# A change to a kernel

A Trainium2 kernel in raw Bass. Each change is traced through the code before it is run; then its result is given, and at the end why.

## The inputs

From the reference program:

~~~python
kernel_name = 'mk_flamingo_gated_d4_seqx_r8_47ca67'
~~~

The reference program's inputs, by name, type and shape:

~~~text
x: float32 [64, 64, 256]
ctx_2048: float32 [64, 64, 256]
_lenS2: int32 [64]
g_xattn: float32 [4]
g_ffn: float32 [4]
L0_ffn_router_weight: float32 [16, 256]
L0_ffn_router_bias: float32 [16]
L0_ffn_gate_up_proj: float32 [16, 256, 512]
L0_ffn_gate_up_proj_bias: float32 [16, 512]
L0_ffn_down_proj: float32 [16, 256, 256]
L0_ffn_down_proj_bias: float32 [16, 256]
L1_ffn_w_gate_up: float32 [1408, 256]
L1_ffn_w_down: float32 [256, 704]
L1_ffn_norm_weight: float32 [256]
L2_xattn_context_lens: int32 [1]
L2_xattn_Wq: float32 [256, 256]
L2_xattn_bq: float32 [256]
L2_xattn_gq: float32 [256]
L2_xattn_Wk: float32 [256, 256]
L2_xattn_bk: float32 [256]
L2_xattn_gk: float32 [256]
L2_xattn_Wv: float32 [256, 256]
L2_xattn_bv: float32 [256]
L2_xattn_Wk_img: float32 [256, 256]
L2_xattn_bk_img: float32 [256]
L2_xattn_gk_img: float32 [256]
L2_xattn_Wv_img: float32 [256, 256]
L2_xattn_bv_img: float32 [256]
L2_xattn_Wo: float32 [256, 256]
L2_xattn_bo: float32 [256]
L2_ffn_w_router: float32 [256, 128]
L2_ffn_w_gate: float32 [256, 1024]
L2_ffn_w_up: float32 [256, 1024]
L2_ffn_w_down: float32 [128, 256]
L2_ffn_amplitudes: float32 [128, 8, 2]
L2_ffn_expert_scale: float32 [128]
L2_ffn_shared_w_gate: float32 [256, 256]
L2_ffn_shared_w_up: float32 [256, 256]
L2_ffn_shared_w_down: float32 [256, 256]
L3_xattn_w_q: float32 [256, 256]
L3_xattn_b_q: float32 [256]
L3_xattn_w_k: float32 [256, 256]
L3_xattn_b_k: float32 [256]
L3_xattn_w_v: float32 [256, 256]
L3_xattn_b_v: float32 [256]
L3_xattn_w_k_img: float32 [256, 256]
L3_xattn_b_k_img: float32 [256]
L3_xattn_w_v_img: float32 [256, 256]
L3_xattn_b_v_img: float32 [256]
L3_xattn_w_o: float32 [256, 256]
L3_xattn_b_o: float32 [256]
L3_xattn_g_q: float32 [256]
L3_xattn_g_k: float32 [256]
L3_xattn_g_k_img: float32 [256]
L3_ffn_Wg: float32 [256, 8]
L3_ffn_w1: float32 [8, 256, 1024]
L3_ffn_w2: float32 [8, 1024, 256]
~~~

## The kernel

This version passes the check below. Parts that the changes do not touch are left out, as marked.

~~~python
from contextlib import ExitStack
import concourse.bass as bass
from concourse import mybir
F32 = mybir.dt.float32
BF16 = mybir.dt.bfloat16
U32 = mybir.dt.uint32
I32 = mybir.dt.int32
ALU = mybir.AluOpType
ACT = mybir.ActivationFunctionType
AX_X = mybir.AxisListType.X
P = 128
BATCH, SEQ, DIM = 64, 64, 256
TILES = BATCH * SEQ // P
KC = DIM // P
# ... lines 15 to 47 left out
    def __init__(self, eng, sem, step=0, per=0, base=0):
        self.eng, self.sem, self.step, self.per, self.base, self.n = eng, sem, step, per, base, 0
# ... lines 50 to 55 left out
class Core:
    def __init__(self, nc, ctx):
        self.nc, self.ctx, self.sems, self.used = nc, ctx, ExitStack(), []
# ... lines 59 to 68 left out
        self.half = sb(ctx, "half", [P, 64], F32)
    def sb(self, ctx, name, shape, dt, side=None):
        return ctx.enter_context(self.nc.sbuf_tensor(name, shape, dt, side=side))
    def ps(self, ctx, name, shape, dt=F32):
        return ctx.enter_context(self.nc.psum_tensor(name, shape, dt))
    def sem(self, name):
        handle = self.sems.enter_context(self.nc.semaphore(name))
        self.used.append(handle.num)
        return handle
# ... lines 78 to 90 left out
def phase_front(core, x, ctx_tiles, g_xattn, g_ffn, ctxT_dram, q_pieces, k_pieces, n_pieces, pairs, slots):
# ... lines 92 to 99 left out
    gates_loaded, w_loaded, made, tanhed, ones_set = (core.sem("fr_" + k) for k in ("gl", "wl", "mk", "th", "on"))
# ... lines 101 to 109 left out
    with ExitStack() as ctx:
# ... lines 111 to 129 left out
        psS = core.ps(ctx, "fr_psS", [P, 512])
        psR = core.ps(ctx, "fr_psR", [P, 512])
        psN = core.ps(ctx, "fr_psN", [P, 4, 512])
        def group(g):
            return slice(g * G, (g + 1) * G)
# ... lines 135 to 137 left out
        with nc.Block() as block:
# ... lines 139 to 188 left out
            def _(pool):
# ... lines 190 to 193 left out
                pool.memset(core.half[:, :], -0.5).then_inc(made, 1)
# ... lines 195 to 208 left out
                for g in range(NG):
# ... lines 210 to 214 left out
                    pool.tensor_tensor(core.rstd[:, group(g)], vareps[:, group(g)], core.half[:, 0:G], ALU.pow).then_inc(powed, 1)
# ... lines 216 to 218 left out
            def _(pe):
                pe.wait_ge(made, 2)
                pe.wait_ge(sel_made, 5)
                for g in range(NG):
# ... lines 223 to 235 left out
                    for k in range(KC):
                        for t in range(G):
                            at = (k * G + t) * H
                            ins = pe.matmul(psS[:, at:at + H], sq[:, t, k * P:(k + 1) * P], heads[:, :], start=True, stop=True)
# ... lines 240 to 259 left out
            def _(act):
# ... lines 261 to 270 left out
                for g in range(NG):
# ... lines 272 to 288 left out
                    act.activation(nrm[:, :, :, :], psS[:, 0:KC * G * H].rearrange("p (k g h) -> p k g h", k=KC, g=G), ACT.Sqrt).then_inc(rooted, 1)
# ... lines 290 to 371 left out
    tiles = rows.rearrange("(t p) d -> p t d", p=P)
# ... lines 373 to 378 left out
def phase_norms(core, name):
    nc = core.nc
    stats_done, aggr_done, powed = core.sem(name + "_stats"), core.sem(name + "_aggr"), core.sem(name + "_pow")
    with ExitStack() as ctx:
        stats = core.sb(ctx, name + "_st", [P, TILES, 6], F32)
        vareps = core.sb(ctx, name + "_ve", [P, TILES], F32)
        with nc.Block() as block:
# ... lines 386 to 395 left out
            def _(pool):
                pool.wait_ge(aggr_done, TILES + 1)
                pool.tensor_tensor(core.rstd[:, :], vareps[:, :], core.half[:, 0:TILES], ALU.pow).then_inc(powed, 1)
                pool.wait_ge(powed, 1)
def phase_project(core, name, E, result, weight_rows=None, weight_cols=None, bias=None, yT_all=None, squares=None, prefetch=None):
# ... lines 401 to 497 left out
def phase_topk(core, name, E, K, lg_all, score_all, gate, kind, capacity=None):
    nc = core.nc
    T = TILES
    chain, found, exped, posed, ioted = (core.sem(name + n) for n in ("_ch", "_fd", "_ex", "_ps", "_io"))
    with ExitStack() as ctx:
# ... lines 503 to 513 left out
        if capacity is not None:
            mask = core.sb(ctx, name + "_mask", [P, T, E], F32)
# ... lines 516 to 520 left out
        with nc.Block() as block:
# ... lines 522 to 539 left out
            def _(pe):
                if capacity is not None:
                    pe.wait_ge(posed, 1)
                    pe.wait_ge(ioted, 4)
                    pe.matmul(psR[:, 0:T * E], before[:, :], mask[:, :, :], start=True, stop=True).then_inc(found, 1)
                    pe.matmul(psC[:, 0:T * E], ones[:, :], mask[:, :, :], start=True, stop=True).then_inc(found, 1)
            @block.vector
            def _(dve):
# ... lines 548 to 572 left out
                for k in range(K):
                    c.link(dve.tensor_tensor(hot[:, 0, :, :], io_b, per_tile(idxf[:, :, k], E), ALU.is_equal))
                    if capacity is not None:
                        if k == 0:
                            c.link(dve.tensor_copy(mask[:, :, :], hot[:, 0, :, :]))
                        else:
                            c.link(dve.tensor_tensor(mask[:, :, :], mask[:, :, :], hot[:, 0, :, :], ALU.add))
# ... lines 580 to 610 left out
def phase_split(core, name, src, pieces, l2norm):
# ... lines 612 to 619 left out
    made = core.sem(name + "_mk")
    n_store = PIECES
    with ExitStack() as ctx:
# ... lines 623 to 625 left out
        if l2norm:
# ... lines 627 to 631 left out
            psS = core.ps(ctx, name + "_psS", [P, 512])
            psT = core.ps(ctx, name + "_psT", [P, 512])
            psN = core.ps(ctx, name + "_psN", [P, G, DIM])
        with nc.Block() as block:
# ... lines 636 to 653 left out
            if l2norm:
# ... lines 655 to 667 left out
                def _(pe):
                    pe.wait_ge(made, 5)
                    @looped(pe, NG)
                    def _(i):
                        pe.wait_ge(squared, i + 1)
                        wait_count(pe, rooted, i)
                        for k in range(KC):
                            for g in range(G):
                                at = (k * G + g) * H
                                ins = pe.matmul(psS[:, at:at + H], sq[:, g, k * P:(k + 1) * P], heads[:, :], start=True, stop=True)
# ... lines 678 to 688 left out
            def _(act):
# ... lines 690 to 696 left out
                for i in range(-1, NG):
# ... lines 698 to 703 left out
                    if front:
                        act.wait_ge(summed, i + 2)
                        act.activation(nrm[:, :, :, :], psS[:, 0:KC * G * H].rearrange("p (k g h) -> p k g h", k=KC, g=G), ACT.Sqrt).then_inc(rooted, 1)
# ... lines 707 to 714 left out
            def _(dve):
                for i in range(-1, NG):
# ... lines 717 to 724 left out
                    elif ahead:
# ... lines 726 to 745 left out
def phase_context(core, ctx_tiles, ctxT_dram):
# ... lines 747 to 750 left out
    with ExitStack() as ctx:
# ... lines 752 to 754 left out
        with nc.Block() as block:
            @block.sync
            def _(sp):
                for g in range(TILES // G):
                    sp.dma_start(cx[:, g * G:(g + 1) * G, :], ctx_tiles[g * G:(g + 1) * G].rearrange("t p c -> p t c")).then_inc(loaded[g], 16)
                for g in range(TILES // G):
                    tiles = slice(g * G, (g + 1) * G)
# ... lines 762 to 780 left out
class Slots:
    TILES_EACH, BUFS = 2, 4
    LOADS = 4 * len(RUNS)
    def __init__(self, core, ctx, name, q_pieces, k_pieces, early, held_first=2):
        self.core, self.name, self.early, self.held_first = core, name, early, held_first
# ... lines 786 to 789 left out
    def hold(self, ctx, part, slots, side=None):
        for o in ("q", "k"):
            tensor = self.core.sb(ctx, f"{self.name}_{o}_{part}", [P, len(slots), HEADS, self.TILES_EACH, DIM], BF16, side=side)
            self.held[o] += [(tensor, m) for m in range(len(slots))]
    def of(self, operand, m):
        tensor, at = self.held[operand][m]
        return tensor[:, at, :, :, :]
    def load(self, eng, operand, s):
# ... lines 798 to 800 left out
        for b in range(2):
            at = HALF * b
            for run in RUNS:
                run_pieces = slice(0, run) if operand == "q" else slice(PIECES - run, PIECES)
# ... lines 805 to 807 left out
def phase_attend(core, name, slots, ctxT_dram, gate, scale, with_max, beside=None, prelude=None):
# ... lines 809 to 816 left out
    S_BANKS = 3 if with_max else 6
# ... lines 818 to 820 left out
    s_done = [core.sem(f"{n}_sd{b}") for b in range(2)]
# ... lines 822 to 825 left out
    exp_done, pv_done, out_done, gathered, v_laid, made, cleared, gated, inverted, scaled, added, ones_set = (
        core.sem(n + k) for k in ("_ex", "_pv", "_ov", "_ga", "_la", "_mk", "_cl", "_gt", "_iv", "_sc", "_ad", "_on"))
    with ExitStack() as ctx:
# ... lines 829 to 839 left out
        psS = core.ps(ctx, n + "_psS", [P, S_BANKS, 512])
        psV = core.ps(ctx, n + "_psV", [P, 2, DIM])
        psN = None if with_max else core.ps(ctx, n + "_psN", [P, 2, DIM])
        def rows(b, count):
            return slice(HALF * b, HALF * b + count)
        def at_tile(operand, partitions, t, h, columns=slice(0, DIM)):
# ... lines 846 to 861 left out
        with nc.Block() as block:
# ... lines 863 to 905 left out
            def _(sp):
# ... lines 907 to 912 left out
                def shift(t):
                    sp.wait_ge(shift_ready, t + 1)
                    for b in range(2):
                        for s in range(2):
                            row = HALF * b + SHIFT + s
                            sp.dma_start(at_tile("q", slice(row, row + 1), t, slice(0, HEADS)),
# ... lines 919 to 930 left out
                for t in range(TILES):
# ... lines 932 to 934 left out
                    if s < NS:
# ... lines 936 to 939 left out
                        elif with_max and t % 2:
# ... lines 941 to 947 left out
            def _(pe):
                def scores(t, h):
                    k = item(t, h)
                    if h == 0 and t % SLOT_TILES == 0:
                        s = t // SLOT_TILES
                        pe.wait_ge(qk_loaded[s % BUFS], 16 * LOADS * (s // BUFS + 1))
                    if k >= 2:
                        pe.wait_ge(ring_read, k - 1)
                    for f in range(2):
                        for b in range(2):
                            ins = pe.matmul(psM[:, k % 2, b, f * DIM:(f + 1) * DIM], at_tile("q", rows(b, ROWS), t, h, slice(f * P, (f + 1) * P)),
                                            at_tile("k", rows(b, ROWS), t, h), start=True, stop=True, tile_position=(HALF * b, 0))
                            if f == 1:
                                ins.then_inc(s_done[b], 1)
                def scores_t(t, h):
                    if h == 0:
                        if with_max:
                            pe.wait_ge(shift_loaded[t % 2], 64 * (t // 2 + 1))
                        elif t % SLOT_TILES == 0:
# ... lines 967 to 971 left out
                    for k in range(KC):
                        for b in range(2):
                            ins = pe.matmul(psS[:, (first + b) % S_BANKS, k * DIM:(k + 1) * DIM], at_tile("k", rows(b, KR), t, h, slice(k * P, (k + 1) * P)),
                                            at_tile("q", rows(b, KR), t, h), start=True, stop=True, tile_position=(HALF * b, 0))
                            if k == KC - 1:
                                ins.then_inc(st_done[b], 1)
                def values(t, part):
                    b, g, k = part // 4, part // 2 % 2, part % 2
                    if part == 0:
# ... lines 981 to 984 left out
                    for q in range(4):
                        ins = pe.matmul(psV[32 * q:32 * q + 2 * V, b, :], vt[:, t % 4, 2 * k + b, g, q, :], pt[:, probs(t, 4 * g + q), b, k, :],
                                        start=(g == 0 and k == 0), stop=(g == 1 and k == KC - 1), tile_position=(0, 32 * q))
# ... lines 988 to 993 left out
                def gather(t, out):
                    pe.wait_ge(out_done, t + 1)
                    for d in range(2):
                        for b in range(2):
                            ins = pe.matmul(out[HALF * b:HALF * b + HALF, d * DIM:(d + 1) * DIM], pick[:, d, :, :, :].rearrange("p g q d -> p (g q d)"),
                                            ov[:, t % 2, b, :], start=True, stop=True, tile_position=(0, HALF * b))
# ... lines 1000 to 1008 left out
                if with_max:
                    for h in range(HEADS):
                        scores(0, h)
                    scores(1, 0)
                    scores(1, 1)
                    turn_and_gather(-1)
                    for h in range(2, HEADS):
                        scores(1, h)
                for t in range(TILES):
                    for h in range(HEADS):
# ... lines 1019 to 1023 left out
                        if t and with_max:
                            for part in ((), (0,), (1,), (2,), (3,), (4,), (5,), (6, 7))[h]:
                                values(t - 1, part)
# ... lines 1027 to 1029 left out
                        if with_max:
                            if t + LEAD < TILES:
                                scores(t + LEAD, h)
                            if h == 1:
                                turn_and_gather(t)
                        elif t and h == 7:
# ... lines 1036 to 1038 left out
                for part in range(HEADS):
                    values(TILES - 1, part)
# ... lines 1041 to 1047 left out
            def _(act):
# ... lines 1049 to 1059 left out
                for t in range(TILES):
                    for h in range(HEADS):
                        if with_max:
                            for b in range(2):
                                act.wait_ge(st_done[b], HEADS * t + h + 1)
                                probs_free(t, h, b)
                                act.activation(pt[:, probs(t, h), b, :, :], psS[:, unit(t, h, b) % S_BANKS, :].rearrange("p (k c) -> p k c", k=KC),
                                               ACT.Exp, scale=scale).then_inc(exp_done, 1)
                        else:
# ... lines 1069 to 1072 left out
                            act.activation(pt[:, probs(t, h), :, :, :], psS[:, first:first + 2, :].rearrange("p b (k c) -> p b k c", k=KC),
# ... lines 1074 to 1079 left out
            def _(dve):
                def maxima(t, h):
                    k = item(t, h)
                    for b in range(2):
                        dve.wait_ge(s_done[b], HEADS * t + h + 1)
# ... lines 1085 to 1147 left out
def phase_turn_weights(core, name, pairs):
# ... lines 1149 to 1151 left out
    with ExitStack() as ctx:
        w = core.sb(ctx, name + "_w", [P, n, KC, DIM], F32)
        wt = core.sb(ctx, name + "_wt", [P, n, KC, DIM], F32)
        ps = core.ps(ctx, name + "_ps", [P, n, 512])
        with nc.Block() as block:
# ... lines 1157 to 1172 left out
            @block.scalar
            def _(act):
                for m in range(n):
                    act.wait_ge(turned, m + 1)
# ... lines 1177 to 1183 stand in the diff
    KBD = KC * 2 * CJ * SEQ
    VBD = 2 * (CH // 2) * 2 * CV
    def __init__(self, core, ctx, name, room_a, room_b, ctxT_dram, weights, kbd_dram, vbd_dram):
        n = self.name = name
        self.core, self.ctxT, self.weights = core, ctxT_dram, weights
        self.kbd_dram, self.vbd_dram = kbd_dram, vbd_dram
        self.w = room_a[:, 0:4, :].rearrange("p (l k) o -> p l k o", l=2)
        self.b = room_a[:, 4:6, :]
# ... lines 1192 to 1198 stand in the diff
        self.vbd = flat[:, 0:2 * self.VBD].rearrange("p (u c) -> p u c", u=2)
        self.query_gain = flat[:, 3584:4096].rearrange("p (l o) -> p l o", l=2)
        self.gained = core.sem(n + "_gn")
        self.square = flat[:, 3072:3072 + self.ITEMS]
        self.base = flat[:, 3200:3200 + self.ITEMS]
        self.rms = flat[:, 3328:3328 + self.ITEMS]
        self.mask = flat[:, 3456:3456 + CJ]
        self.psK = core.ps(ctx, n + "_psK", [P, 2, 512])
        self.psT = core.ps(ctx, n + "_psT", [P, 2, 512])
        self.made, self.w_loaded, self.projected, self.biased, self.squared, self.based, self.powed = (
            core.sem(n + k) for k in ("_mk", "_wl", "_pj", "_bi", "_sq", "_bs", "_pw"))
# ... lines 1210 to 1227 left out
    def sync(self, sp):
        def store_keys(i):
            u = i % 2
            sp.wait_ge(self.keys_laid, i + 1)
            sp.dma_start(self.kbd_dram[i // TILES][i % TILES], self.kbd[:, u, :]).then_inc(self.k_stored[u], 16)
# ... lines 1233 to 1245 left out
    def gpsimd_setup(self, pool):
        pool.memset(self.vbd, 0.0).then_inc(self.made, 1)
        pool.memset(self.mask, 1.0).then_inc(self.made, 1)
        pool.wait_ge(self.made, 2)
        for u in range(2):
# ... lines 1251 to 1266 stand in the diff
            pool.tensor_tensor(self.rms[:, i:i + 1], self.base[:, i:i + 1], self.core.half[:, 0:1], ALU.pow).then_inc(self.powed, 1)
    def tensor(self, pe):
        def project(i):
            layer, u = i // TILES, i % 2
# ... lines 1271 to 1291 left out
        turn(self.ITEMS - 2)
        turn(self.ITEMS - 1)
    def scalar(self, act):
        def square(i):
            act.wait_ge(self.biased, i + 1)
# ... lines 1297 to 1303 stand in the diff
                square(i)
                square(i + 1)
            if i >= 2:
                act.wait_ge(self.v_stored[u], 16 * (i // 2))
            for b in range(2):
                for hh in range(2):
                    src = self.kv[SEQ * b:SEQ * b + SEQ, i % 4, DIM:2 * DIM].rearrange("p (a h w) -> p a h w", h=2, w=CW)[:, :, hh, :]
                    dst = self.vbd[SEQ * hh:SEQ * hh + SEQ, u, :].rearrange("p (b a h w) -> p b a h w", b=2, h=2, w=CV)
                    ins = act.activation(dst[:, b, :, hh, 0:CW], src, ACT.Copy)
            ins.then_inc(self.values_laid, 1)
# ... lines 1314 to 1320 stand in the diff
        dve.wait_ge(self.projected, i + 1)
        if i >= 4:
            dve.wait_ge(self.values_laid, i - 3)
        dve.tensor_tensor(self.kv[:, i % 4, :], self.psK[:, u, :], self.b[:, layer, :], ALU.add).then_inc(self.biased, 1)
    def norm(self, dve, i):
# ... lines 1326 to 1331 left out
    def lay(self, dve, i):
# ... lines 1333 to 1336 left out
        src = self.psT[:, u, 0:DIM].rearrange("p (x a c) -> p x a c", a=1, c=SEQ).broadcast_to([P, 2 * KC, CJ, SEQ])
        mask = self.mask.rearrange("p (a j b) -> p a j b", a=1, b=1).broadcast_to([P, 2 * KC, CJ, SEQ])
        dve.tensor_tensor(self.kbd[:, u, :].rearrange("p (x j c) -> p x j c", j=CJ, c=SEQ), src, mask, ALU.mult).then_inc(self.keys_laid, 1)
# ... lines 1340 to 1359 left out
def phase_cross(core, name, kbd_dram, vbd_dram, wq, bq, wo, bo, gate, prefetch=None):
    nc = core.nc
    n = name + "_"
    XC = DIM // 2
    NK = 4
    w_loaded, bias_scaled, bias_added = (core.sem(n + k) for k in ("wl", "bs", "ba"))
# ... lines 1366 to 1372 stand in the diff
    k_loaded = [core.sem(f"{n}kl{m}") for m in range(NK)]
    v_loaded = [core.sem(f"{n}vl{m}") for m in range(NK)]
    with ExitStack() as ctx:
        sb, ps = core.sb, core.ps
        wqs = sb(ctx, n + "wq", [P, KC, DIM], F32)
# ... lines 1378 to 1381 left out
        kbd = sb(ctx, n + "kbd", [P, NK, KC, 2, CJ * SEQ], F32)
        vbd = sb(ctx, n + "vbd", [P, NK, 2, CH // 2, 2 * CV], F32)
# ... lines 1384 to 1392 left out
        qT = sb(ctx, n + "qT", [P, 3, KC, P], F32)
        prob = sb(ctx, n + "prob", [P, 2, CH, SEQ], F32)
        pT = sb(ctx, n + "pT", [P, 2, CH // 2, P], F32)
        mx = sb(ctx, n + "mx_sb", [P, CH], F32)
        rden = sb(ctx, n + "rden", [P, CH], F32)
        o = sb(ctx, n + "o", [P, 2, DIM], F32)
# ... lines 1399 to 1405 stand in the diff
        heads = psO[:, 0:CH * CV].rearrange("p (h w) -> p h w", w=CV)
        def ok(t):
            return 0 <= t < TILES
        with nc.Block() as block:
            @block.sync
            def _(sp):
# ... lines 1412 to 1414 left out
                sp.dma_start(bias_out[:, :], bo.rearrange("(a n) -> a n", a=1).broadcast_to([P, DIM])).then_inc(w_loaded, 16)
                sp.dma_start(wos[:, :, :], wo.rearrange("(k p) o -> p k o", p=P)).then_inc(w_loaded, 16)
                def load_values(t):
                    if t >= NK:
                        sp.wait_ge(pv_done, t - NK + 1)
# ... lines 1420 to 1427 stand in the diff
                    if t == 8 and prefetch is not None:
                        prefetch(sp)
                load_values(TILES - 2)
                load_values(TILES - 1)
            @block.gpsimd
            def _(pool):
                pool.memset(ones[:, :], 1.0).then_inc(ones_made, 1)
                for s in range(-6, TILES + 1):
                    t = s + 6
                    if ok(t):
# ... lines 1438 to 1440 left out
                        pool.tensor_tensor(core.rstd[:, t:t + 1], vareps[:, t:t + 1], core.half[:, 0:1], ALU.pow).then_inc(rooted, 1)
# ... lines 1442 to 1448 left out
                    if ok(t):
                        pool.wait_ge(sum_copied, t + 1)
                        pool.tensor_scalar(base[:, t:t + 1], square[:, t:t + 1], CW / DIM, CW * 1e-6, ALU.mult, ALU.add).then_inc(q_based, 1)
                        pool.wait_ge(q_based, t + 1)
                        pool.tensor_tensor(rms[:, t:t + 1], base[:, t:t + 1], core.half[:, 0:1], ALU.pow).then_inc(q_rooted, 1)
# ... lines 1454 to 1460 left out
            def _(pe):
# ... lines 1462 to 1471 left out
                def project(t):
# ... lines 1473 to 1476 left out
                    if t:
                        pe.wait_ge(q_ready, t)
# ... lines 1479 to 1484 left out
                def sum_squares(t):
                    u = t % 2
                    if t == 0:
                        pe.wait_ge(ones_made, 1)
                    pe.wait_ge(q_added, t + 1)
                    pe.wait_ge(y_copied, min(t + 3, TILES))
# ... lines 1491 to 1510 stand in the diff
                    for r in range(2):
                        if t:
                            pe.wait_ge(p_copied, 2 * (t - 1) + r + 1)
                        for x in range(4):
                            h = CH // 2 * r + 2 * x
                            ins = pe.transpose(psP[:, r, x, :], prob[:, u, h:h + 2, :].rearrange("p h c -> p (h c)"), core.ident[:, :])
                        ins.then_inc(p_turned, 1)
                def values(t):
                    u, m = t % 2, t % NK
                    pe.wait_ge(p_copied, 2 * t + 2)
                    pe.wait_ge(v_loaded[m], 16 * (t // NK + 1))
                    if t:
                        pe.wait_ge(o_ready, t)
# ... lines 1524 to 1530 stand in the diff
                    ins.then_inc(pv_done, 1)
                def turn_out(t):
                    u = t % 2
                    pe.wait_ge(o_ready, t + 1)
# ... lines 1535 to 1539 left out
                def project_out(t):
                    u = t % 2
                    pe.wait_ge(o_copied, t + 1)
                    pe.wait_ge(q_ready, min(t + 7, TILES))
                    if t:
                        pe.wait_ge(added, t)
                    for k in range(KC):
                        ins = pe.matmul(psQ[:, 1, :], oT[:, u, k, :], wos[:, k, :], start=(k == 0), stop=(k == KC - 1))
# ... lines 1548 to 1560 stand in the diff
                        sum_squares(s + 2)
                    if ok(s - 2):
                        turn_out(s - 2)
                    if ok(s - 3):
                        project_out(s - 3)
            @block.scalar
            def _(act):
                for s in range(-4, TILES + 3):
# ... lines 1569 to 1582 left out
                    if ok(t):
                        act.wait_ge(shifted, t + 1)
# ... lines 1585 to 1587 left out
                    if ok(t):
                        act.wait_ge(q_ready, t + 1)
                        if t >= 2:
                            act.wait_ge(q_added, t - 1)
                        act.activation(sqT[:, t % 2, :, :], qT[:, t % 3, :, :], ACT.Square).then_inc(q_squared, 1)
# ... lines 1593 to 1603 left out
            def _(dve):
                dve.wait_ge(w_loaded, 16 * 5)
                dve.tensor_scalar(bias_out[:, :], bias_out[:, :], gate, None, ALU.mult).then_inc(bias_scaled, 1)
                for s in range(-6, TILES + 4):
# ... lines 1608 to 1614 left out
                        dve.scalar_tensor_tensor(out=core.xs[:, t, :], in0=psQ[:, 1, :], scalar=gate, in1=core.xs[:, t, :],
                                                 op0=ALU.mult, op1=ALU.add).then_inc(added, 1)
                    if ok(s + 6):
                        t = s + 6
                        dve.wait_ge(surveyed, t + 1)
# ... lines 1620 to 1628 stand in the diff
                            dve.wait_ge(p_turned, 2 * (t - 2) + 2)
                        dve.tensor_tensor(prob[:, t % 2, :, :], rows, mx[:, :].rearrange("p (h a) -> p h a", a=1).broadcast_to([P, CH, SEQ]),
                                          ALU.subtract).then_inc(shifted, 1)
                    if ok(s + 3):
# ... lines 1633 to 1640 stand in the diff
                    if ok(s + 5):
                        t = s + 5
                        dve.wait_ge(rooted, t + 1)
                        if t >= 2:
                            dve.wait_ge(y_turned, t - 1)
                        dve.tensor_scalar(y[:, t % 2, :], core.xs[:, t, :], core.mv[:, t, 0:1], core.rstd[:, t:t + 1],
                                          ALU.subtract, ALU.mult).then_inc(y_ready, 1)
                    if ok(s - 1):
                        t = s - 1
                        dve.wait_ge(pv_done, t + 1)
                        dve.reciprocal(rden[:, :], heads[:, :, CW]).then_inc(inverted, 1)
# ... lines 1652 to 1654 left out
                        dve.tensor_tensor(o[:, t % 2, :].rearrange("p (h w) -> p h w", w=CW), heads[:, :, 0:CW],
                                          rden[:, :].rearrange("p (h a) -> p h a", a=1).broadcast_to([P, CH, CW]), ALU.mult).then_inc(o_ready, 1)
# ... lines 1657 to 1659 left out
class BitPrelude:
    G = 4
    LAG = 6
    def __init__(self, core, ctx, gate_up, down, norm_weight):
        self.core, self.gate_up_dram, self.down_dram, self.norm_dram = core, gate_up, down, norm_weight
# ... lines 1665 to 1671 left out
        self.part = core.sb(ctx, "bp_part", [P, 2], F32)
# ... lines 1673 to 1682 left out
    def sum_weights(self, dve, m):
# ... lines 1684 to 1686 left out
        dve.tensor_reduce(self.part[:, m:m + 1], w[:, :, :].rearrange("p o i -> p (o i)"), AX_X, ALU.add, apply_absolute_value=True).then_inc(self.summed, 1)
    def root(self, pool, g):
        rows = slice(g * self.G, (g + 1) * self.G)
        var, half = self.core.mv[:, rows, 1], self.core.half[:, 0:self.G]
# ... lines 1691 to 1693 left out
        c.link(pool.tensor_tensor(self.tmp[:, 1, :], self.tmp[:, 0, :], half, ALU.pow))
# ... lines 1695 to 1697 left out
        c.link(pool.tensor_tensor(self.tmp[:, 3, :], self.tmp[:, 2, :], half, ALU.pow))
        c.link(pool.tensor_tensor(self.rr[:, rows], self.tmp[:, 3, :], self.tmp[:, 1, :], ALU.mult))
        c.close()
def phase_bit(core, prelude, gate):
# ... lines 1702 to 1705 left out
    made, total, mu_step, mu_ready, gu_cut, down_cut, cut_step, w_turned, w_copied = (
        core.sem(n + k) for k in ("mk", "to", "ms", "mr", "gc", "dc", "cs", "wt", "wc"))
# ... lines 1708 to 1710 left out
    with ExitStack() as ctx:
        sb, ps = core.sb, core.ps
# ... lines 1713 to 1723 left out
        qT = sb(ctx, n + "qT", [P, 2, G, KC, P], BF16)
# ... lines 1725 to 1744 left out
        def ok(t):
            return 0 <= t < TILES
# ... lines 1747 to 1753 left out
        with nc.Block() as block:
# ... lines 1755 to 1788 left out
            def _(pe):
                pe.wait_ge(made, 2)
                pe.matmul(psD[:, 0:2], ones[:, :], prelude.part[:, :], start=True, stop=True).then_inc(total, 1)
# ... lines 1792 to 1815 left out
                def gate_up(t):
# ... lines 1817 to 1819 left out
                    for b in range(4):
# ... lines 1821 to 1824 left out
                        for k in range(KC):
                            ins = pe.matmul(psG[:, b, 0:HALF], qT[:, t // G % 2, t % G, k, :], guT[:, k, b * HALF:(b + 1) * HALF],
# ... lines 1827 to 1866 left out
            def _(act):
# ... lines 1868 to 1881 left out
                def copy_inputs(g):
# ... lines 1883 to 1885 left out
                    act.activation(qT[:, g % 2, :, :, :], psI[:, :].rearrange("p (j k c) -> p j k c", j=G, k=KC), ACT.Copy).then_inc(i_copied, 1)
# ... lines 1887 to 1918 left out
            def _(dve):
# ... lines 1920 to 1929 left out
                def inputs(g, piece):
                    v, rows = g % 2, slice(g * G, (g + 1) * G)
# ... lines 1932 to 2007 left out
    K, I = 8, 128
# ... lines 2009 to 2020 left out
def phase_basis_ffn(core, wg, wu, ws, wd, loaded, w_router, amplitudes, expert_scale, gate):
    nc = core.nc
    K, I, E, TOP = 8, 128, 128, 4
# ... lines 2024 to 2029 left out
    g_done, u_done, s_done, g_tanhed, s_tanhed, glued, s_glued, shared, m_turned, m_copied, down_done, added, basised, mixing, mixed = (
        core.sem(n + k) for k in ("g", "u", "s", "gt", "st", "gl", "sg", "sh", "mt", "mc", "d", "a", "bb", "mi", "mx"))
    with ExitStack() as ctx:
        sb, ps = core.sb, core.ps
# ... lines 2034 to 2065 left out
        psS = ps(ctx, n + "psS", [P, 512])
# ... lines 2067 to 2069 left out
        C_SCORE, C_LOGIT, C_MIX = slice(0, E), slice(E, 2 * E), slice(2 * E, 2 * E + K)
        def ok(t):
            return 0 <= t < TILES
        def column(tile, t):
            return tile[:, t:t + 1]
        with nc.Block() as block:
# ... lines 2076 to 2081 left out
            def _(pool):
                pool.iota(iota[:, :], pattern=[[1, E]], base=0, channel_multiplier=0,
                          allow_small_or_imprecise_dtypes=True).then_inc(numbered, 1)
                for t in range(TILES):
# ... lines 2086 to 2088 left out
                    pool.tensor_tensor(column(core.rstd, t), column(vareps, t), core.half[:, 0:1], ALU.pow).then_inc(rooted, 1)
                pool.wait_ge(rooted, TILES)
            @block.tensor
            def _(pe):
# ... lines 2093 to 2135 left out
                def share(t):
                    if t >= 1:
                        pe.wait_ge(shared, t)
                    for k in range(KC):
                        ins = pe.matmul(psS[:, :], yT[:, t % 3, k, :], ws[:, k, :, :], start=(k == 0), stop=(k == KC - 1))
                    ins.then_inc(s_done, 1)
# ... lines 2142 to 2179 left out
            def _(act):
# ... lines 2181 to 2194 left out
                for s in range(-2, TILES + 1):
# ... lines 2196 to 2218 left out
                    if ok(s):
                        act.wait_ge(s_done, s + 1)
                        if s >= 1:
                            act.wait_ge(shared, s)
                        act.activation(ths[:, :], psS[:, 0:DIM], ACT.Tanh, scale=0.5).then_inc(s_tanhed, 1)
# ... lines 2224 to 2226 left out
            def _(dve):
# ... lines 2228 to 2273 left out
                def shared_rows(t):
                    dve.wait_ge(s_tanhed, t + 1)
                    dve.wait_ge(s_done, t + 1)
                    dve.scalar_tensor_tensor(out=ths[:, :], in0=ths[:, :], scalar=1.0, in1=psS[:, 0:DIM], op0=ALU.add, op1=ALU.mult).then_inc(s_glued, 1)
# ... lines 2278 to 2280 left out
                    dve.scalar_tensor_tensor(out=m[:, t % 2, 1:3, :].rearrange("p k c -> p (k c)"), in0=psS[:, DIM:2 * DIM], scalar=0.5, in1=ths[:, :],
# ... lines 2282 to 2338 left out
def phase_slots(core, name, E, K, lg_all, weight, slot, gate, capacity=None, expert_of=None):
    nc = core.nc
    T = TILES
# ... lines 2342 to 2344 left out
    with ExitStack() as ctx:
# ... lines 2346 to 2353 left out
        mask = sb(ctx, name + "_mask", [P, T, E], F32)
# ... lines 2355 to 2359 left out
        before = sb(ctx, name + "_before", [P, P], F32)
        ones = sb(ctx, name + "_ones", [P, P], F32)
        tiles = sb(ctx, name + "_tiles", [P, 3, E], F32)
# ... lines 2363 to 2369 left out
        with nc.Block() as block:
# ... lines 2371 to 2389 left out
            def _(pe):
                pe.wait_ge(posed, 1)
                pe.wait_ge(ioted, 5)
                pe.matmul(psR[:, 0:T * E], before[:, :], mask[:, :, :], start=True, stop=True).then_inc(found, 1)
                pe.matmul(psC[:, 0:T * E], ones[:, :], mask[:, :, :], start=True, stop=True).then_inc(found, 1)
            @block.vector
            def _(dve):
# ... lines 2397 to 2411 left out
                c.link(dve.tensor_tensor(mask[:, :, :], hot[:, 0, :, :], hot[:, 1, :, :], ALU.add))
                for k in range(2, K):
                    c.link(dve.tensor_tensor(mask[:, :, :], mask[:, :, :], hot[:, k, :, :], ALU.add))
# ... lines 2415 to 2454 left out
def phase_scatter(core, name, K, slot, rows_in, limit, mark, prefetch, pairs=None):
# ... lines 2456 to 2524 left out
def phase_route_scatter(core, w_router, weight, rows_in, limit, mark, gate, prefetch):
# ... lines 2526 to 2534 left out
    with ExitStack() as ctx:
        sb = core.sb
        wr = sb(ctx, n + "wr", [P, KC, E], F32)
        before = sb(ctx, n + "before", [P, P], F32)
# ... lines 2539 to 2553 left out
        mask = sb(ctx, n + "mask", [P, 2, G, E], F32)
# ... lines 2555 to 2563 left out
        def group(g):
            return slice(g * G, (g + 1) * G)
        def each(ap, count):
            return ap.rearrange("p (t a) -> p t a", a=1).broadcast_to([P, G, count])
        with nc.Block() as block:
# ... lines 2569 to 2573 left out
            def _(pool):
# ... lines 2575 to 2586 left out
                def root(h):
                    pool.wait_ge(eased, h + 1)
                    both = slice(2 * h * G, 2 * (h + 1) * G)
                    pool.tensor_tensor(core.rstd[:, both], vareps[:, both], core.half[:, 0:2 * G], ALU.pow).then_inc(rooted, 1)
# ... lines 2591 to 2603 left out
            def _(pe):
# ... lines 2605 to 2627 left out
                def count(g):
# ... lines 2629 to 2632 left out
                    pe.matmul(psR[:, 0:G * E], before[:, :], mask[:, g % 2, :, :].rearrange("p t e -> p (t e)"), start=True, stop=False)
# ... lines 2634 to 2661 left out
            def _(dve):
                dve.wait_ge(numbered, 7)
                def statistics(h):
# ... lines 2665 to 2671 left out
                    both = slice(tiles[0], tiles[-1] + 1)
# ... lines 2673 to 2681 left out
                def choose(g):
# ... lines 2683 to 2700 left out
                    dve.tensor_tensor(mask[:, v, :, :], hot[:, v, 0, :, :], hot[:, v, 1, :, :], ALU.add).then_inc(masked, 1)
                def carry_on(g):
# ... lines 2703 to 2707 left out
                    for j in range(G):
                        dve.wait_ge(carried, g * (G + 1) + j + 1)
                        dve.tensor_tensor(prefix[:, j + 1, :], prefix[:, j, :], mask[:, g % 2, j, :], ALU.add).then_inc(carried, 1)
# ... lines 2711 to 2746 left out
class TokenRows:
    BATCH = 16
    def __init__(self, core, ctx, name, K, tiles, mark, rows_out):
        self.core, self.K, self.tiles, self.mark, self.rows_out = core, K, tiles, mark, rows_out
# ... lines 2751 to 2753 left out
        self.same = core.sb(ctx, name + "_same", [P, self.BATCH, K], F32)
# ... lines 2755 to 2765 left out
    def find(self, dve, t):
# ... lines 2767 to 2771 left out
        batch = slice(t, t + B)
# ... lines 2773 to 2786 left out
def phase_combine(core, name, K, weight, rows_out, out=None):
# ... lines 2788 to 2791 left out
    tiles = rows_out[0:TILES * P * K, :].rearrange("(t p k) d -> t p k d", p=P, k=K)
    with ExitStack() as ctx:
        rows = core.sb(ctx, name + "_rows", [P, BUFS, K, DIM], F32)
        stats = core.sb(ctx, name + "_stats", [P, TILES, 6], F32)
        vareps = core.sb(ctx, name + "_ve", [P, TILES], F32)
        with nc.Block() as block:
            @block.sync
            def _(sp):
                for t in range(TILES):
# ... lines 2801 to 2805 left out
                    if t >= BUFS and (t - BUFS + 1) % GROUP == 0:
                        g = slice(t - BUFS + 1 - GROUP, t - BUFS + 1)
# ... lines 2808 to 2833 left out
            if out is None:
                @block.gpsimd
                def _(pool):
                    pool.wait_ge(aggr_done, TILES + 1)
                    pool.tensor_tensor(core.rstd[:, :], vareps[:, :], core.half[:, 0:TILES], ALU.pow).then_inc(powed, 1)
                    pool.wait_ge(powed, 1)
def phase_combine_split(core, name, K, weight, rows_out, q_pieces, slots):
# ... lines 2841 to 2846 left out
    made, weighed, paired, summed, added, stats_done, aggr_done, eps_done, powed = (
        core.sem(name + k) for k in ("_mk", "_wg", "_pa", "_su", "_ad", "_st", "_ag", "_ep", "_pw"))
# ... lines 2849 to 2852 left out
    tiles = rows_out[0:TILES * P * K, :].rearrange("(t p k) d -> t p k d", p=P, k=K)
    with ExitStack() as ctx:
        sb = core.sb
        rows = sb(ctx, name + "_rows", [P, BUFS, K, DIM], F32)
# ... lines 2857 to 2865 left out
        psS = core.ps(ctx, name + "_psS", [P, 512])
        psR = core.ps(ctx, name + "_psR", [P, 512])
        psN = core.ps(ctx, name + "_psN", [P, G, DIM])
        def group(g):
            return slice(g * G, (g + 1) * G)
        with nc.Block() as block:
# ... lines 2872 to 2903 left out
            def _(pool):
# ... lines 2905 to 2922 left out
                for i in range(NG):
# ... lines 2924 to 2926 left out
                    pool.tensor_tensor(core.rstd[:, group(i)], vareps[:, group(i)], core.half[:, 0:G], ALU.pow).then_inc(powed, 1)
                pool.wait_ge(powed, NG)
            @block.tensor
            def _(pe):
                pe.wait_ge(made, 5)
                for i in range(2, NG + 2):
# ... lines 2933 to 2947 left out
                    for s in head_sums:
# ... lines 2949 to 2951 left out
                        for k in range(KC):
                            for t in range(G):
                                at = (k * G + t) * H
                                ins = pe.matmul(psS[:, at:at + H], sq[:, t, k * P:(k + 1) * P], heads[:, :], start=True, stop=True)
# ... lines 2956 to 2966 left out
            def _(act):
# ... lines 2968 to 2974 left out
                for i in range(NG + 3):
                    if 0 <= i - 2 < NG:
                        act.wait_ge(head_summed, i - 1)
                        act.activation(nrm[:, :, :, :], psS[:, 0:KC * G * H].rearrange("p (k g h) -> p k g h", k=KC, g=G), ACT.Sqrt).then_inc(rooted, 1)
# ... lines 2979 to 3045 left out
        self.core, self.gate_up, self.gate_up_b, self.down, self.down_b = core, gate_up, gate_up_b, down, down_b
# ... lines 3047 to 3087 left out
        sb, ps = core.sb, core.ps
# ... lines 3089 to 3232 left out
def phase_experts3(core, rows_in, rows_out, w1, w2, w1s, w2s, w_loaded):
# ... lines 3234 to 3243 left out
    with ExitStack() as ctx:
        sb, ps = core.sb, core.ps
# ... lines 3246 to 3257 left out
        with nc.Block() as block:
# ... lines 3259 to 3280 left out
            def _(sp):
# ... lines 3282 to 3291 left out
                def pair(j, last):
                    for g in range(NG):
                        if g + 2 < NG:
                            load(j, g + 2)
                        elif not last:
# ... lines 3297 to 3302 left out
                for j in range(E // 2):
                    pair(j, j == E // 2 - 1)
            @block.tensor
            def _(pe):
# ... lines 3307 to 3335 left out
                def pair(j, last):
                    for g in range(NG):
                        if g + 1 < NG:
                            up(j, g + 1)
                        elif not last:
# ... lines 3341 to 3343 left out
                        elif not last:
# ... lines 3345 to 3349 left out
                for j in range(E // 2):
                    pair(j, j == E // 2 - 1)
# ... lines 3352 to 3361 left out
def flamingo_decoder(nc, a, out):
# ... lines 3363 to 3368 left out
    kbd = [dram(f"kbd{k}", [TILES, P, KeysValues.KBD]) for k in range(2)]
# ... lines 3370 to 3375 left out
    with ExitStack() as ctx:
        core = Core(nc, ctx)
# ... lines 3378 to 3387 left out
        with ExitStack() as c:
# ... lines 3389 to 3391 left out
            with ExitStack() as c1:
# ... lines 3393 to 3399 left out
                with ExitStack() as c2:
                    experts.hold_bias(c2)
                    with ExitStack() as c3:
                        pairs = KeysValues(core, c3, "kv", *experts.rooms(), ctxT, key_weights, kbd, vbd)
# ... lines 3404 to 3416 left out
        with ExitStack() as c:
            weights, prefetch = basis_weights(core, c, *(a["L2_ffn_" + k] for k in (
                "w_gate", "w_up", "w_down", "shared_w_gate", "shared_w_up", "shared_w_down")))
            phase_cross(core, "cr2", kbd[0], vbd[0], a["L2_xattn_Wq"], a["L2_xattn_bq"], a["L2_xattn_Wo"], a["L2_xattn_bo"],
# ... lines 3421 to 3424 left out
        phase_cross(core, "cr3", kbd[1], vbd[1], turned[0], a["L3_xattn_b_q"], turned[3], a["L3_xattn_b_o"], x_gate(3))
# ... lines 3426 to 3443 left out
def kernel(**inputs):
# ... lines 3445 to 3454 left out
    out = nc.dram_tensor("out_0_dram", (BATCH, SEQ, DIM), _mybir.dt.float32, kind="ExternalOutput").ap()
# ... lines 3456 to 3458 left out
~~~

## The check

Each version is built for the chip and then run in the instruction-level simulator with its race detector on. The run must end, and the outputs must be finite and agree with the reference within bounds. A version can fail by a data race, a semaphore race, a deadlock, NaN or inf, wrong values, a read of memory that it has not written, or a refusal by the build. The simulator fills memory that was never written with NaN and refuses most reads of bytes that still belong to an earlier tile. The race detector takes semaphore waits and drains, with what follows from them, as order. Queue order serves between TensorE's matmuls and transposes, except in the row-tile case below; on another engine it does not order a compute instruction's write after an earlier compute instruction's read, whatever the distance. It also counts as data races, when nothing orders them, two engines on one PSUM bank and 32-partition quadrant, reads included; two matmuls from different row tiles of one tiling mode into one bank and quadrant; and two Pool instructions in which different Q7 cores both read or both write the same 16 partitions, the cores being counted from each operand's start partition. A wait on an engine's compute instruction covers its earlier compute instructions. Most reads of SBUF or PSUM bytes last written under another tensor's name are refused, padding included.

## Change 1, to the kernel above

~~~diff
--- before.py
+++ after.py
@@ -1177,7 +1177,8 @@
                     act.activation(wt[:, m, :, :], ps[:, m, :].rearrange("p (k o) -> p k o", k=KC), ACT.Copy).then_inc(copied, 1)
 CH = 16
 CW = DIM // CH
-CJ = 4
+CJ = 2
+CR = CJ * CW
 CV = CW + 1
 class KeysValues:
     ITEMS = 2 * TILES
@@ -1192,7 +1193,7 @@
         self.gain = room_a[:, 6, :].rearrange("p (l o) -> p l o", l=2)
         self.kn = room_a[:, 7, :].rearrange("p (u o) -> p u o", u=2)
         self.kv = room_a[:, 8:12, :]
-        self.kbd = room_a[:, 12:16, :].rearrange("p (u x) c -> p u (x c)", u=2)
+        self.kbd = room_a[:, 12:14, :]
         flat = room_b[:, :, :].rearrange("p e c -> p (e c)")
         self.ct = flat[:, 1088:2112].rearrange("p (u k c) -> p u k c", u=4, k=KC)
         self.junk = flat[:, 2112:2112 + DIM]
@@ -1251,16 +1252,17 @@
             v = self.vbd[:, u, :].rearrange("p (x h w) -> p x h w", h=2, w=CV)
             for hh in range(2):
                 pool.memset(v[SEQ * hh:SEQ * hh + SEQ, :, hh, CW], 1.0).then_inc(self.made, 1)
-        for half in range(2):
-            rows = self.mask[SEQ * half:SEQ * half + SEQ, :]
+        pool.wait_ge(self.made, 6)
+        for part in range(P // CR):
+            rows = self.mask[CR * part:CR * part + CR, :]
             pool.affine_select(out=rows, in_=rows, compare_op=ALU.is_ge, fill=0.0, base=0,
                                pattern=[[-CW, CJ]], channel_multiplier=1).then_inc(self.made, 1)
-        pool.wait_ge(self.made, 8)
-        for half in range(2):
-            rows = self.mask[SEQ * half:SEQ * half + SEQ, :]
+        pool.wait_ge(self.made, 10)
+        for part in range(P // CR):
+            rows = self.mask[CR * part:CR * part + CR, :]
             pool.affine_select(out=rows, in_=rows, compare_op=ALU.is_ge, fill=0.0, base=CW - 1,
                                pattern=[[CW, CJ]], channel_multiplier=-1).then_inc(self.made, 1)
-        pool.wait_ge(self.made, 10)
+        pool.wait_ge(self.made, 14)
     def gpsimd(self, pool, tile):
         for i in (2 * tile, 2 * tile + 1):
             pool.wait_ge(self.based, i + 1)
@@ -1297,7 +1299,7 @@
             if i:
                 act.wait_ge(self.squared, i)
             act.activation(self.junk, self.kv[:, i % 4, 0:DIM], ACT.Square, accum_out=self.square[:, i:i + 1]).then_inc(self.squared, 1)
-        act.wait_ge(self.made, 10)
+        act.wait_ge(self.made, 14)
         for i in range(self.ITEMS):
             u = i % 2
             if u == 0:
@@ -1314,7 +1316,7 @@
     def vector_setup(self, dve):
         dve.wait_ge(self.w_loaded, 16 * 12)
         dve.tensor_tensor(self.gain, self.gain, self.query_gain, ALU.mult).then_inc(self.gained, 1)
-        dve.wait_ge(self.made, 10)
+        dve.wait_ge(self.made, 14)
         dve.wait_ge(self.gained, 1)
     def bias(self, dve, i):
         layer, u = i // TILES, i % 2
@@ -1366,7 +1368,7 @@
     surveyed, averaged, eased, rooted, y_ready, y_turned, y_copied = (core.sem(n + k) for k in ("sv", "av", "es", "rt", "yr", "yt", "yc"))
     q_done, q_ready, q_squared, q_added, q_summed, sum_copied, q_based, q_rooted, ones_made = (
         core.sem(n + k) for k in ("qd", "qr", "qs", "qa", "qu", "uc", "qb", "qo", "om"))
-    s_done = [core.sem(f"{n}sd{r}") for r in range(2)]
+    s_done = [core.sem(f"{n}sd{g}") for g in range(2 * CJ)]
     maxed, shifted, exped, p_turned, p_copied, pv_done, inverted, o_ready = (
         core.sem(n + k) for k in ("mx", "sf", "ex", "pt", "pc", "pv", "iv", "or"))
     o_turned, o_copied, out_done, added = (core.sem(n + k) for k in ("ot", "oc", "od", "ad"))
@@ -1399,7 +1401,7 @@
         oT = sb(ctx, n + "oT", [P, 2, KC, P], F32)
         psT = ps(ctx, n + "psT", [P, 2, DIM])
         psQ = ps(ctx, n + "psQ", [P, 2, DIM])
-        psS = ps(ctx, n + "psS", [P, 2, KC, CJ * SEQ])
+        psS = ps(ctx, n + "psS", [P, 2, KC, 2, CJ * SEQ])
         psP = ps(ctx, n + "psP", [P, 2, 4, P])
         psO = ps(ctx, n + "psO", [P, 512])
         psU = ps(ctx, n + "psU", [P, 512])
@@ -1420,8 +1422,8 @@
                     sp.dma_start(vbd[:, t % NK, :, :, :].rearrange("p b a c -> p (b a c)"), vbd_dram[t]).then_inc(v_loaded[t % NK], 16)
                 for t in range(TILES):
                     if t >= NK:
-                        for r in range(2):
-                            sp.wait_ge(s_done[r], t - NK + 1)
+                        for g in range(2 * CJ):
+                            sp.wait_ge(s_done[g], t - NK + 1)
                     sp.dma_start(kbd[:, t % NK, :, :, :].rearrange("p k b c -> p (k b c)"), kbd_dram[t]).then_inc(k_loaded[t % NK], 16)
                     if t >= 2:
                         load_values(t - 2)
@@ -1491,20 +1493,22 @@
                     if t:
                         pe.wait_ge(sum_copied, t)
                     pe.matmul(psT[:, 1, 0:1], sqsum[:, u, :], ones[:, :], start=True, stop=True).then_inc(q_summed, 1)
-                def scores(t):
+                def scores(t, j):
                     u, m = t % 3, t % NK
-                    pe.wait_ge(q_ready, t + 1)
-                    pe.wait_ge(k_loaded[m], 16 * (t // NK + 1))
-                    if t:
-                        pe.wait_ge(shifted, t)
+                    if j == 0:
+                        pe.wait_ge(q_ready, t + 1)
+                        pe.wait_ge(k_loaded[m], 16 * (t // NK + 1))
+                        if t:
+                            pe.wait_ge(shifted, t)
                     for k in range(KC):
                         for b in range(2):
                             for r in range(2):
-                                rows = slice(SEQ * r, SEQ * r + SEQ)
-                                ins = pe.matmul(psS[SEQ * b:SEQ * b + SEQ, r, k, :], qT[rows, u, k, SEQ * b:SEQ * b + SEQ],
-                                                kbd[rows, m, k, b, :], start=True, stop=True, tile_position=(SEQ * r, SEQ * b))
+                                g = 2 * j + r
+                                rows = slice(CR * g, CR * g + CR)
+                                ins = pe.matmul(psS[SEQ * b:SEQ * b + SEQ, r, k, j, :], qT[rows, u, k, SEQ * b:SEQ * b + SEQ],
+                                                kbd[rows, m, k, b, :], start=True, stop=True, tile_position=(CR * g, SEQ * b))
                                 if k == KC - 1 and b == 1:
-                                    ins.then_inc(s_done[r], 1)
+                                    ins.then_inc(s_done[g], 1)
                 def turn_probs(t):
                     u = t % 2
                     pe.wait_ge(exped, t + 1)
@@ -1524,7 +1528,7 @@
                     for r in range(2):
                         for k in range(KC):
                             for j in range(2):
-                                pair = 4 * k + 2 * r + j
+                                pair = 4 * k + 2 * j + r
                                 for b in range(2):
                                     ins = pe.matmul(psO[SEQ * b:SEQ * b + SEQ, 2 * CV * pair:2 * CV * (pair + 1)], pT[:, u, 4 * r + 2 * k + j, SEQ * b:SEQ * b + SEQ],
                                                     vbd[:, m, b, pair, :], start=True, stop=True, tile_position=(0, SEQ * b))
@@ -1548,13 +1552,17 @@
                     ins.then_inc(out_done, 1)
                 for s in range(-4, TILES + 3):
                     if ok(s + 1):
-                        scores(s + 1)
+                        scores(s + 1, 0)
                     if ok(s + 4):
                         turn_y(s + 4)
-                    if ok(s):
-                        turn_probs(s)
                     if ok(s + 3):
                         project(s + 3)
+                    elif ok(s):
+                        turn_probs(s)
+                    if ok(s + 1):
+                        scores(s + 1, 1)
+                    if ok(s) and ok(s + 3):
+                        turn_probs(s)
                     if ok(s - 1):
                         values(s - 1)
                     if ok(s + 2):
@@ -1620,9 +1628,9 @@
                         dve.bn_aggr(core.mv[:, t, :], stats[:, t % 2, :]).then_inc(averaged, 1)
                     if ok(s + 1):
                         t = s + 1
-                        for r in range(2):
-                            dve.wait_ge(s_done[r], t + 1)
-                        rows = psS[:, :, :, :].rearrange("p r k (j c) -> p (r k j) c", c=SEQ)
+                        for g in range(2 * CJ):
+                            dve.wait_ge(s_done[g], t + 1)
+                        rows = psS[:, :, :, :, :].rearrange("p r k j (h c) -> p (r k j h) c", c=SEQ)
                         dve.tensor_reduce(mx[:, :], rows, AX_X, ALU.max).then_inc(maxed, 1)
                         dve.wait_ge(maxed, t + 1)
                         if t >= 2:
@@ -1633,8 +1641,8 @@
                         t = s + 3
                         dve.wait_ge(q_done, t + 1)
                         if t >= 3:
-                            for r in range(2):
-                                dve.wait_ge(s_done[r], t - 2)
+                            for g in range(2 * CJ):
+                                dve.wait_ge(s_done[g], t - 2)
                             dve.wait_ge(q_squared, t - 2)
                         dve.tensor_tensor(qT[:, t % 3, :, :], psQ[:, 0, :].rearrange("p (k c) -> p k c", k=KC),
                                           bias_q[:, :].rearrange("p (k a) -> p k a", a=1).broadcast_to([P, KC, P]), ALU.add).then_inc(q_ready, 1)
~~~

### Trace

1. The diff, hunk by hunk:
   - `CJ` goes 4 to 2 and `CR = 32` is new, so `KBD` goes from 1024 to 512.
   - `self.kbd` becomes `room_a[:, 12:14, :]`.
   - `gpsimd_setup` builds the mask in four 32-row parts, with waits on `made` at 6, 10 and 14. The act and dve waits go from 10 to 14.
   - `s_done` becomes four semaphores.
   - `psS` becomes `[P, 2, KC, 2, CJ*SEQ]`.
   - The sp kbd load waits on four semaphores.
   - `scores(t, j)` uses 32-row tiles.
   - `values` uses another `pair`.
   - In the PE loop, `scores` is split in two and `turn_probs` moves.
   - The dve score read and the dve `qT` reuse wait on four semaphores.

2. `self.kbd`. The old view split rows 12 to 15 into u=2 by two rows, each u holding `KBD` = 1024 floats, so a row is 512. The new view is [P, 2, 512], and `KBD` = 2·2·2·64 = 512. In `lay`, x=4, j=2, c=64 gives 512. `kbd_dram` is shaped from `KeysValues.KBD`, and the load view `kbd[:, t % NK]` is KC·2·128 = 512. All sizes agree, and `lay` writes every byte that is stored.

3. Mask counts. The two opening memsets bring `made` to 2, and the u/hh memsets add 4, giving 6. Four selects give 10 and four more give 14. The waits are 6, 10, 14, with act and dve at 14. The wait for 2 ahead of them is unchanged; any other wait on `made` would be in left-out lines. Values: within a part, p−16j ≥ 0 and 15+16j−p ≥ 0, so `mask[p, j]` is 1 exactly for (p mod 32)//16 = j.

4. Do Pool cores collide? Cores are counted from the operand's start. The vbd memset at start 64 serves partitions 96 to 111 with core 2, while the select at start 96 serves them with core 0. The new `pool.wait_ge(self.made, 6)` stands between them. Parts within a round have disjoint partitions, and the second round repeats the same starts behind the wait for 10. The later full-height `pow` follows the wait for 14. The question closes on those three waits.

5. Head indexing. Partition p of chunk k belongs to head 8k + p//16. With g = 2j+r = p//32 and h the mask column, the head is 8k+4j+2r+h.
   - It is stored at `psS[., r, k, j, (h c)]`, and dve flattens to index 8r+4k+2j+h.
   - `turn_probs` takes h = 8r+2x with x = 2k+j, so the transposed pair holds both mask columns of one g.
   - `values` reads `pT` slot 4r+2k+j and uses pair 4k+2j+r, whose heads begin at 8k+4j+2r.
   - Test r=1, k=0, j=0: heads 2 and 3, partitions 32 to 63, pair 1. Test r=0, k=1, j=1: heads 12 and 13, pair 6, rows 64 to 95 of chunk 1.

   The assignment is consistent. The zeroed column of the mask removes the other head in each 32-row contraction.

6. Operands of the new matmul. Stationary is [32, 64], moving is [32, 128], output is 64 partitions by 128 fp32. The positions are (0/32/64/96, 0/64), equal to the operands' start partitions, which the Trainium skill's TensorE page requires at 32-multiples including 96. `psS` is 2·2·2·128·4 = 4096 B, so it still has two banks and r picks the bank. Every matmul starts and stops its own columns, so bit clearing loses no sum. The reshape in `rows` merges contiguous dims into 16 by 64, matching `mx`.

7. Row tiles meeting in a bank. Bank 0 now gets row tile 0 (j=0) and row tile 2 (j=1). Bank 1 gets tiles 1 and 3. The Trainium skill's PSUM page warns that different row tiles in one bank and quadrant collide. Inside one call, r=0 goes to bank 0 and r=1 to bank 1, so no pair shares a bank. Between `scores(s+1, 0)` and `scores(s+1, 1)` no printed semaphore wait covers the first call. What stands there is a full-height instruction:
   - s = −1: `turn_y(3)`, then `project(2)`.
   - Middle s: `turn_y(s+4)` and `project(s+3)`.
   - s = TILES−4: `project(TILES-1)`.
   - s = TILES−3 and TILES−2: the `elif ok(s)` branch, `turn_probs(s)`.

   `turn_probs` transposes all 128 rows of `prob` against `core.ident`. `project` is printed only in part, but it contracts over KC chunks of P. Each overlaps every row tile, so it is not a separate concurrent row tile: queue order holds from j=0 to it and from it to j=1. That chain is the order relied on, and no trip lacks a link.

8. From `scores(t-1, 1)` to `scores(t, 0)`: `pe.wait_ge(shifted, t)` follows a dve subtraction that itself follows waits on all four `s_done`. That orders both the bank reuse and the dve reads. `scores(t, 1)` has no wait of its own, but its engine already passed `shifted`, `q_ready` and `k_loaded` in j=0.

9. `s_done` counts. Each g is incremented once per tile, on k=1, b=1, by the last matmul of that row tile. dve waits t+1 for all four, sp waits t−NK+1 for all four, and `qT` reuse waits t−2 for all four. For t=3, `qT` slot 0 is rewritten after tile 0's four groups: values 1,1,1,1. No reader of `qT` or `kbd` among the four groups is uncovered.

10. Can the moved `turn_probs(s)` deadlock? `project(s+3)` and `scores(s+1, 1)` now precede it. `project` waits on `q_ready` ≥ s+3, produced in dve step s−1. That step needs the four score groups of tile s (PE step s−1), `p_turned` of tile s−2, and q of tile s+2 from PE step s−1. None needs `turn_probs(s)`. The other waits of `project` and the act copies are in left-out lines. On the printed schedule, `project(s+3)` needs y turned in PE step s−1, again earlier. dve step s waits for `scores(s+1, 1)`, which no longer sits behind `turn_probs(s)` in most trips, and whose own predecessors come from step s−1. No cycle appears.

11. The moved transposes against memory: they write `psP` after `p_copied` of the preceding tile. `prob` is rewritten only after `p_turned` of tile t−2. At the tail the `elif` and the later `if ok(s) and ok(s + 3)` are exclusive, so each tile is turned once; for s = TILES−1 only the `elif` runs.

12. Weighing: layouts, head order, counts and operand sizes agree. The riskiest new access is `scores(s+1, 1)` writing a bank just written by another row tile. It is closed by the full-height `project(s + 3)` or `elif ok(s): turn_probs(s)` on every trip. A PSUM race there remains the likeliest failure if that chain were not counted as order. The forecast is a pass.

Verdict before the run: it passes the check (chance of passing: 79 in 100).

### Result

The version failed with a data race.

~~~text
PsumBankConflict: PSUM bank conflict (core 0): PE WRITE(cr2_psS) and the earlier PE WRITE(cr2_psS) both use PSUM bank 2, partitions 0-31, and nothing orders them: the earlier instruction is PE instruction #8035 and engine PE is only synchronized with PE instructions through #8030. PSUM collision: two Tensor Engine matmuls from different row tiles (stationary operands at SBUF partitions 0 and 64, tiling mode 32x64) write the same PSUM bank quadrant (partitions 0-63 and 0-63) without ordering. The PE array runs different row tiles of one tiling mode concurrently; on trn2 this is NRT error 1004 (PSUM_COLLISION) at 4 or more fp32 columns per matmul and silently wrong sums at 1-2 columns.
Prior Instruction I-35638 :  PE Matmult out=[dt.float32@cr2_psS_set+256:[[1024, 64], [1, 128]]] in=[dt.float32@cr2_kbd_set+256:[[2048, 32], [1, 128]], dt.float32@cr2_qT_set+128:[[768, 32], [1, 64]]] start_tensor_calc=True stop_tensor_calc=True tile_size=(32, 64) tile_position=(0, 0) 
Current Instruction I-35653 :  PE Matmult out=[dt.float32@cr2_psS_set+128:[[1024, 64], [1, 128]]] in=[dt.float32@cr2_kbd_set+131072:[[2048, 32], [1, 128]], dt.float32@cr2_qT_set+49152:[[768, 32], [1, 64]]] start_tensor_calc=True stop_tensor_calc=True tile_size=(32, 64) tile_position=(64, 0) 
~~~

## Trying a fix

The message names two matmuls of tile 0 in `cr2_psS`, bank 2. The earlier, #8035 at position (0, 0), writes +256: r=0, k=1, j=0, b=0. The current one, at (64, 0), writes +128: r=0, k=0, j=1, b=0. PE is synchronized with itself only through #8030. Trip s=-1 issues `scores(0, 0)`, `turn_y(3)`, `project(2)`, `scores(0, 1)`. Step 7 trusted the full-height work between, but queue order does not serve across two row tiles of one tiling mode in one bank and quadrant, and no semaphore covers the j=0 matmuls. The change's `if j == 0:` leaves `scores(t, 1)` without any wait, while `rows = slice(CR * g, CR * g + CR)` puts row tiles 0 and 64 in bank 2, and 32 and 96 in bank 3. The j=1 call must wait for the j=0 counts of the same tile; inside `scores`, this covers every trip and both phases.

~~~diff
--- before.py
+++ after.py
@@ -1501,4 +1501,7 @@
                         if t:
                             pe.wait_ge(shifted, t)
+                    else:
+                        for r in range(2):
+                            pe.wait_ge(s_done[r], t + 1)
                     for k in range(KC):
                         for b in range(2):
~~~

`s_done[0]` and `s_done[1]` reach t+1 on the last j=0 matmuls of each bank, so both waits cover all eight. They were issued earlier on PE and need nothing later, so no deadlock comes from the waits; the next increments follow them in `scores(t+1, 0)`. The opposite crossing stays covered by `shifted`. The remaining risk is a second fault around the moved `turn_probs`, whose neighbours are partly left out. A pass is likely. Chance of passing: 88 in 100.

The patched version passed the check.

The run confirms the patch: both waits held and no second fault showed, though the patched version was not run on a chip. It cures the fault, because the j=1 matmuls now start after the completion of the j=0 groups they share a bank with. The 32-row tiles, the smaller `KBD` and the moved `turn_probs` stay. The forecast rested on left-out neighbours of `turn_probs` only for its stated risk.

## Why change 1 failed

The check takes queue order between TensorE instructions "except in the row-tile case below", with semaphore waits and drains as order. In the earlier kernel r picked both the row tile and the bank, so each bank received one row tile, which protected it. The message and the Trainium skill's PSUM page both say such a collision harms trn2. Whether the full-height matmuls between would keep the two apart on a chip is not run and not settled. The body of `turn_y` is left out and that of `project` is printed only in part, so the full height of the work between the two named matmuls is inferred.

The trace in hindsight. Step 7 went wrong. It found the pair of row tiles and saw that "no printed semaphore wait covers the first call", then closed the question with "queue order holds from j=0 to it and from it to j=1". That assumed a full-height instruction between two row tiles links them. The PSUM page leaves synchronization of row tiles to software. The missing wait was already seen, in step 8 too; reading it against the check's words "except in the row-tile case below" would have shown the fault. Step 12 repeated the closure, though it named this as the likeliest failure.

Step 10 also misspeaks: `scores(s+1, 1)` did not leave a place behind `turn_probs(s)`, since the old `scores(s + 1)` already stood before it. Deciding parts of steps 3, 5 and 9 hold: `made` at 6, 10 and 14, the head indices, and `s_done` once per tile.

To carry over. When a change lets two row tiles of one tiling mode write one PSUM bank and quadrant, look for a semaphore wait or a drain that orders the two writes; a full-height matmul queued between them is not counted as such an order.
